# A change to a kernel

A Trainium2 kernel in raw Bass. Each change is traced through the code before it is run; then its result is given, and at the end why.

## The inputs

The reference program's inputs, by name, type and shape:

~~~text
x: float32 [32, 128, 512]
ctx_2048: float32 [32, 128, 512]
L0_attn_Wq: float32 [512, 512]
L0_attn_Wk: float32 [512, 512]
L0_attn_Wv: float32 [512, 512]
L0_attn_Wo: float32 [512, 512]
L0_xattn_gamma: float32 []
L0_ffn_w1: float32 [2048, 512]
L0_ffn_b1: float32 [2048]
L0_ffn_ln_g: float32 [2048]
L0_ffn_ln_b: float32 [2048]
L0_ffn_w2: float32 [512, 2048]
L0_ffn_b2: float32 [512]
~~~

## The kernel

This version passes the check below. Parts that the changes do not touch are left out, as marked.

~~~python
from contextlib import ExitStack
import concourse.bass as bass
import numpy as np
from concourse import mybir
F32 = mybir.dt.float32
F32R = mybir.dt.float32r
BF16 = mybir.dt.bfloat16
I16 = mybir.dt.int16
ALU = mybir.AluOpType
ACT = mybir.ActivationFunctionType
AX = mybir.AxisListType
P = 128
S = 128
D = 512
KC = D // P
NH = 16
DH = D // NH
HPC = P // DH
XH = 8
# ... lines 20 to 45 left out
def self_attention(nc, ctx, tiles, NB, t_in, scratch, w_stage, w_abs, spare, psum, sems):
# ... lines 47 to 74 left out
    neg_max = sb("neg_max", [P, HPC, KC])
# ... lines 76 to 268 left out
    def scalar(act):
        for n in range(4):
            act.wait_ge(w_ld[n], 16)
            dst = w_hi[:, :, n * D:(n + 1) * D] if n < 3 else wo_hi[:, :, :]
            act.activation(dst, stage[n][:, :, :], ACT.Copy).then_inc(w_hi_done, 1)
        def query(b):
# ... lines 275 to 277 left out
            act.activation(q_raw[:, :], q_ps[:, :], ACT.Copy,
                           scale=float(1.0 / np.sqrt(np.float32(DH)))).then_inc(q_raw_done, 1)
        def values(b):
# ... lines 281 to 283 left out
            act.activation(v[:, :, :, :].rearrange("p c j d -> p (c j d)"), v_ps[:, :], ACT.Copy).then_inc(
                v_done, 1)
        def q_transposed(b):
# ... lines 287 to 290 left out
            act.activation(qT[:, :, :], q_ps[:, :].rearrange("p (c n) -> p c n", c=KC), ACT.Copy).then_inc(
                qT_done, 1)
        def k_transposed(b):
            act.wait_ge(k_tr, b + 1)
            act.activation(kT[:, :, :], k_ps[:, :].rearrange("p (c n) -> p c n", c=KC), ACT.Copy).then_inc(
                kT_done, 1)
        def exponentials(b, j):
# ... lines 298 to 300 left out
            for c in range(KC):
                last = act.activation(prob[:, j, c, :], s_ps[j][:, c * P:(c + 1) * P], ACT.Exp,
                                      bias=neg_max[:, j, c:c + 1], accum_out=den[:, j, c:c + 1])
            last.then_inc(exp_done, 1)
        def prob_transposed(b, j):
# ... lines 306 to 308 left out
            act.activation(probT[:, j, :, :], s_ps[j][:, :].rearrange("p (c n) -> p c n", c=KC), ACT.Copy).then_inc(
                pT_act, 1)
        def out_high(b):
# ... lines 312 to 314 left out
            act.activation(oT_hi[:, :, :], o_ps[:, :].rearrange("p (c n) -> p c n", c=KC), ACT.Copy).then_inc(
# ... lines 316 to 353 left out
    def vector(dve, begin):
# ... lines 355 to 378 left out
        def maxima(b, j):
# ... lines 380 to 382 left out
            dve.tensor_reduce(neg_max[:, j, :], s_ps[j][:, :].rearrange("p (c n) -> p c n", c=KC), AX.X, ALU.max,
# ... lines 384 to 472 left out
        def transpose(src, dst, done):
            for c in range(KC):
                last = pe.transpose(dst[:, c * P:(c + 1) * P], src[:, c * P:(c + 1) * P], ident[:, :])
            last.then_inc(done, 1)
# ... lines 477 to 549 left out
def cross_attention(nc, ctx, NB, t_in, scratch, psum, sems, weights):
    XG = XH // 2
    PAIRS = XH * KC // 2
# ... lines 553 to 567 left out
    smax = [sb(f"smax{g}", [P, 2, 2, KC]) for g in range(2)]
    neg_max = [sb(f"neg_max{g}", [XG * KC, P]) for g in range(2)]
    max_part = [sb(f"max_part{g}", [XG * KC, PARTS, P], F32R) for g in range(2)]
# ... lines 571 to 575 left out
    m_ps = [m_all[:, 2 * i:2 * i + 2, :] for i in range(2)]
# ... lines 577 to 586 left out
    neg_done = sems["neg_done"]
# ... lines 588 to 602 left out
    def after(s, p):
        return s + p, 1 - p
# ... lines 605 to 617 left out
    def sync(sp):
        def load_stacks(s, p, g):
# ... lines 620 to 622 left out
            def part_rows(src, e, part, n):
                rows_of = src[bass.ds(b * (PARTS * P) + part * P, n * P), :].rearrange(
                    "(r h) q -> r h q", h=XH)
                return rows_of[:, XG * g + 2 * e:XG * g + 2 * e + 2, :]
# ... lines 627 to 662 left out
        def step(s, p, first, last, load):
# ... lines 664 to 670 left out
            if load:
                for e in range(2):
                    sp.wait_ge(score_done[e], PAIRS * t + PAIRS // 2)
# ... lines 674 to 678 left out
            if load:
                for e in range(2):
                    sp.wait_ge(score_done[e], PAIRS * t + PAIRS)
# ... lines 682 to 693 left out
            if t == 1:
                load_den(NB - 2)
            if t == 2:
                store_rden(NB - 2)
                store_heads(NB - 1, 0)
            if t == 3:
                store_heads(NB - 1, 1)
            if t == 4:
                load_den(NB - 1)
            if t == 6:
                store_rden(NB - 1)
        return begin, main, rest
    def ones(pool):
        n = 0
        for c in (cs[0][0], cs[0][1], cs[1][0], cs[1][1]):
            for e in range(2):
                pool.memset(c[HALF * e + 32:HALF * (e + 1), :, :].bitcast(F32), 1.0).then_inc(ones_done, 1)
                n += 1
                pool.wait_ge(ones_done, n)
        for v in vT:
            pool.memset(v[:, :, :, XD:2 * XD], 1.0).then_inc(ones_done, 1)
            n += 1
            pool.wait_ge(ones_done, n)
    def gpsimd(pool):
        def values(s, p, first=False):
            b = 2 * s + p
            pool.wait_ge(cT_ld, 16 * b + 16)
            if not first:
                pool.wait_ge(av_done, STEPS * (b - 1))
            pool.sem_inc(pool_passed, 1)
            pool.tensor_scalar(vT[p][:, :, :, 0:XD], cT_in[:, :, :].rearrange("p c (h d) -> p c h d", h=XH),
                               1.0, 0.0, ALU.mult, ALU.add).then_inc(vT_done, 1)
        def store_max(s, p, g, first=False):
            at = 4 * (2 * s + p) + 2 * g
            pool.wait_ge(neg_done, 2 * (2 * s + p) + g + 1)
            if not first:
                s_before, p_before = before(s, p)
                pool.wait_ge(max_ld[p_before][g], 16 * MAX_LOADS * s_before + 16 * MAX_LOADS)
            pool.sem_inc(pool_passed, 1)
            pool.tensor_scalar(max_part[g][:, 0, :], neg_max[g][:, :], 1.0, 0.0, ALU.mult, ALU.add).then_inc(
                part_done, 1)
            pool.wait_ge(part_done, at + 1)
            pool.tensor_tensor(max_part[g][:, 1, :], neg_max[g][:, :], max_part[g][:, 0, :].bitcast(F32),
                               ALU.subtract).then_inc(part_done, 1)
            pool.wait_ge(part_done, at + 2)
            pool.sem_inc(pool_passed, 1)
            for e in range(2):
                for j in range(PARTS):
                    row = HALF * e + STACK + j
                    pool.dma_start(xs[p][g][row:row + 1, :, :].rearrange("r h q -> r (h q)").bitcast(F32),
                                   max_part[g][2 * KC * e:2 * KC * (e + 1), j, :].bitcast(F32)).then_inc(max_ld[p][g], 16)
        def begin(k):
            if k == 0:
                values(0, 0, first=True)
            if k == 1:
                store_max(0, 0, 0, first=True)
        def step(s, p, first, last):
            store_max(s, p, 1, first=first)
            if not last:
                values(*after(s, p), first=first)
            weights["of"].prepare(pool, 4 * s + 2 * p)
            if not last:
                store_max(*after(s, p), 0)
                weights["of"].prepare(pool, 4 * s + 2 * p + 1)
        def main():
            for n in ("part_st", "cpart_st"):
                pool.wait_ge(sems[n], 16 * PARTS * NB)
            pool.wait_ge(sems["x1_st"], 16 * NB)
            weights["of"].constants(pool)
            for s in range(NB // 2):
                step(s, 0, s == 0, False)
                step(s, 1, False, s == NB // 2 - 1)
        return begin, main
    def scalar(act):
        def copy_heads(b, g, first=False):
            act.wait_ge(av_done, STEPS * b + KC * (g + 1))
            if not first:
                act.wait_ge(heads_st[g], 16 * b)
            act.activation(heads[g][:, :], av_ps[:, :], ACT.Copy).then_inc(heads_done, 1)
        def evict_max(b, g, first=False):
# ... lines 774 to 797 stand in the diff
        evict_max(0, 0, first=True)
        pairs(act, pair)
        copy_heads(NB - 1, 1)
    def vector(dve):
        def pair_max(b, u):
            slot, qc = divmod(u, KC)
            g, j = divmod(slot, 2)
            dve.wait_ge(max_score, PAIRS * b + u + 1)
            dve.tensor_reduce(smax[g][:, :, j, qc], m_ps[u % 2][:, :, :], AX.X, ALU.max,
                              negate=True).then_inc(max_done, 1)
        def reciprocals(b, first=False):
            dve.wait_ge(den_ld, 32 * b + 32)
            dve.reciprocal(rcp[:, :], den[:, :]).then_inc(rden_done, 1)
            dve.wait_ge(rden_done, 2 * b + 2)
            if not first:
                dve.wait_ge(rden_st, 16 * b)
            dve.tensor_scalar(rden[:, :], rcp[:, :], gamma[:, 0:1], None, ALU.mult).then_inc(rden_done, 1)
        def begin(u, to):
            while u < to:
                pair_max(0, u)
                u += 1
        def step(s, p, first, second, last):
            t = 2 * s + p
            for n in range(STEPS):
                if n == 5 and not first:
                    reciprocals(t - 1, first=second)
                if not last:
                    for j in range(2):
                        pair_max(t + 1, 2 * n + j)
        def pair(s, first, last):
            step(s, 0, first, False, False)
            weights["of"].scale(dve, s)
            if not last:
                step(s, 1, False, first, False)
        def main():
            dve.memset(rcp[:, :], 0.0).then_inc(rden_done, 1)
            dve.wait_ge(rden_done, 1)
            dve.wait_ge(const_ld, 32)
            pairs(dve, pair, apart=(weights["of"].SCALE_PAIR,))
        def rest(t):
            if t == 2:
                reciprocals(NB - 2)
            if t == 6:
                reciprocals(NB - 1)
        return begin, main, rest
    def tensor(pe):
        def max_unit(s, p, u, first=False, after_mt=None):
            b = 2 * s + p
            slot, qc = divmod(u, KC)
            g, j = divmod(slot, 2)
            if u % (PAIRS // 2) == 0:
                pe.wait_ge(stack_ld[p][g], 16 * STACK_LOADS * s + 16 * STACK_LOADS)
            if not (first and u < 2):
                pe.wait_ge(max_done, PAIRS * b + u - 1)
            if after_mt is not None:
                pe.wait_ge(neg_done, after_mt)
            for e in range(2):
                last = pe.matmul(m_ps[u % 2][:, e, :], xs[p][g][half(e, STACK), j, qc * P:(qc + 1) * P],
                                 cs[p][g][half(e, STACK), j, :], start=True, stop=True)
# ... lines 857 to 863 stand in the diff
            g, lc = divmod(n, KC)
            if part == (1 if lc == 0 else 0):
                pe.wait_ge(exp_done, UNITS * b + XG * n + XG)
                if n == 0:
                    pe.wait_ge(vT_done, b + 1)
                if lc == 0 and not (first and g == 0):
                    pe.wait_ge(heads_done, 2 * b + g)
            if lc == 0:
                if part == 0:
                    return
                cols = slice(0, D)
            else:
                cols = slice(part * D // 2, (part + 1) * D // 2)
            for h in range(XG):
                e, j = divmod(h, 2)
                last = pe.matmul(av_ps[2 * XD * h:2 * XD * (h + 1), cols], vT[p][:, lc, XG * g + h, :],
                                 prob[(XG * n + 2 * j + e) % 8][:, cols], start=(lc == 0),
                                 stop=(lc == KC - 1 and part == 1))
            if part == 1:
                last.then_inc(av_done, 1)
        def score(s, p, u, halves, first):
            t = 2 * s + p
            n, j = divmod(u, 2)
            g, lc = divmod(n, KC)
            if u % (PAIRS // 2) == 0:
                pe.wait_ge(max_ld[p][g], 16 * MAX_LOADS * s + 16 * MAX_LOADS)
            free = UNITS * t + 2 * u + halves[-1] - 2
            if free > 0:
                pe.wait_ge(exp_done, free)
            for e in halves:
                pe.matmul(e_ps[bank_of(UNITS * t + 2 * u + e)][:, :], cs[p][g][half(e), j, lc * P:(lc + 1) * P],
                          xs[p][g][half(e), j, :], start=True, stop=True).then_inc(score_done[e], 1)
        def step(s, p, first, second, last):
            t = 2 * s + p
            def attended(n, part):
                if n:
                    products(s, p, n - 1, part, first=first)
                elif not first:
# ... lines 902 to 919 stand in the diff
        def begin(u, to):
            if u == 0:
# ... lines 922 to 930 stand in the diff
            pairs(pe, pair)
            for part in range(2):
                products(NB // 2 - 1, 1, STEPS - 1, part)
        return begin, main
    return late, ones, (sync, gpsimd, scalar, vector, tensor), xs[1][1]
def feed_forward(nc, ctx, NB, t_in, scratch, stage, w_abs, psum, sems, out):
    N1 = F // D
    B1_ROWS = 3
    RING = 6
    def sb(name, shape, dt=F32):
        return ctx.enter_context(nc.sbuf_tensor("c_" + name, shape, dt))
    def sem(name):
        return ctx.enter_context(nc.semaphore("c_" + name))
    w1 = sb("w1", [P, KC, F], BF16)
    w2 = sb("w2", [P, FC, D], BF16)
    w_total = sb("w_total", [P, 2, P])
    w_mean = sb("w_mean", [P, 2])
    w_scale = sb("w_scale", [P, 2])
    ident = sb("ident", [P, P])
    ident_b = sb("ident_b", [P, P], BF16)
    b1_rows = sb("b1_rows", [B1_ROWS, F], F32R)
    ln_g = sb("ln_g", [P, F])
    ln_b = sb("ln_b", [P, F])
    b2 = sb("b2", [P, D])
    neg_half = sb("neg_half", [P, 1])
    magic_low = sb("magic_low", [P, 1])
    neg_low = sb("neg_low", [P, 1])
    head = sb("head", [P, D])
    rden = sb("rden", [P, D])
    x1 = sb("x1", [P, D])
    x2_head = sb("x2_head", [P, D])
    x2_sum = sb("x2_sum", [P, D])
    x2 = sb("x2", [P, D])
    up_bn = sb("up_bn", [P, 6])
    up_mv = sb("up_mv", [P, 2])
    up_var = sb("up_var", [P, 1])
    up_rstd = sb("up_rstd", [P, 1])
    up_max = sb("up_max", [P, 1])
    up_ratio = sb("up_ratio", [P, 1])
    up_ms = sb("up_ms", [P, 1])
    up_rms = sb("up_rms", [P, 1])
    up_top = sb("up_top", [P, 1])
    up_inv = sb("up_inv", [P, 1])
    up_q = sb("up_q", [P, 1])
    up_dq = sb("up_dq", [P, RING])
    up_undq = sb("up_undq", [P, 1])
    up_undq_part = sb("up_undq_part", [P, B1_ROWS], F32R)
    undqT = sb("undqT", [B1_ROWS, P], F32R)
    x2_rnd = sb("x2_rnd", [P, D])
    xqT = sb("xqT", [P, KC, P], BF16)
    h_even, square, ln_even, h_rnd = [stage[:, i * F:(i + 1) * F] for i in range(KC)]
    h_act = (h_even, sb("h_odd", [P, F])[:, :])
    h_ln = (ln_even, sb("ln_odd", [P, F])[:, :])
    mid_sum = sb("mid_sum", [P, 2])
    mid_neg = sb("mid_neg", [P, 2])
    mid_ss = sb("mid_ss", [P, 2])
    mid_var = sb("mid_var", [P, 1])
    mid_rstd = sb("mid_rstd", [P, 1])
    dn_ss = sb("dn_ss", [P, 1])
    dn_max = sb("dn_max", [P, 1])
    dn_ms = sb("dn_ms", [P, 1])
    dn_rms = sb("dn_rms", [P, 1])
    dn_top = sb("dn_top", [P, 1])
    dn_inv = sb("dn_inv", [P, 1])
    dn_q = sb("dn_q", [P, 1])
    dn_dq = sb("dn_dq", [P, 1])
    hqT = sb("hqT", [P, FC, P], BF16)
    x2_again = sb("x2_again", [P, D])
    x2_b2 = sb("x2_b2", [P, D])
    y_sum = sb("y_sum", [P, D])
    dn_bn = sb("dn_bn", [P, 6])
    dn_mv = sb("dn_mv", [P, 2])
    dn_var = sb("dn_var", [P, 1])
    dn_rstd = sb("dn_rstd", [P, 1])
    result = sb("result", [P, D])
    w_acc, w_tmp = [w2[:, FC // 2 * i:FC // 2 * (i + 1), :].rearrange("p a b -> p (a b)").bitcast(F32) for i in range(2)]
    b1_in = w_acc[0:1, :]
    b1_lo = w_tmp[0:1, :].bitcast(F32R)
    h_ps, (xqT_ps, *hqT_banks), y_ps = psum
    hqT_ps = [bank[:, :].bitcast(BF16) for bank in hqT_banks]
# ... lines 1011 to 1417 left out
    def scalar(act):
# ... lines 1419 to 1428 left out
        def xq_transposed(b):
# ... lines 1430 to 1434 left out
            act.activation(undqT[:, :], undqT_ps, ACT.Copy).then_inc(xqT_done, 1)
# ... lines 1436 to 1660 left out
    def tensor(pe):
# ... lines 1662 to 1664 left out
        pe.wait_ge(sems["neg_done"], 2 * NB)
# ... lines 1666 to 1727 left out
def decoder_layer(nc, NB, t_in, out):
# ... lines 1729 to 1738 left out
    with ExitStack() as ctx:
# ... lines 1740 to 1744 left out
        sems = {n: ctx.enter_context(nc.semaphore(n))
                for n in ("x1_st", "part_st", "cpart_st", "sum_done", "exp_done", "max_done", "neg_done", "heads_done",
                          "rden_done", "rden_st")}
        sems["heads_st"] = [ctx.enter_context(nc.semaphore(f"heads_st{g}")) for g in range(2)]
# ... lines 1749 to 1832 left out
~~~

## The check

Each version is built for the chip and then run in the instruction-level simulator with its race detector on. The run must end, and the outputs must be finite and agree with the reference within bounds. A version can fail by a data race, a semaphore race, a deadlock, NaN or inf, wrong values, a read of memory that it has not written, or a refusal by the build. The simulator fills memory that was never written with NaN and refuses most reads of bytes that still belong to an earlier tile.

## Change 1, to the kernel above

~~~diff
--- before.py
+++ after.py
@@ -774,24 +774,24 @@
             act.wait_ge(mt_done, 2 * b + g + 1)
             if not first:
                 act.wait_ge(part_done, 4 * b + 2 * g - 2)
-            act.activation(neg_max[g][:, :], m_ps[0][0:XG * KC, 0, 0:P], ACT.Copy).then_inc(neg_done, 1)
+            act.activation(neg_max[g][:, :], m_ps[1][0:XG * KC, 0, 0:P], ACT.Copy).then_inc(neg_done, 1)
         def step(t, first, second=False, last=False):
             for n in range(STEPS):
                 for j in range(XG):
                     k = XG * n + j
+                    if j == 0 and n == 1 and not first:
+                        copy_heads(t - 1, 1, first=second)
+                    if j == 0 and n == 5:
+                        copy_heads(t, 0, first=first)
                     act.wait_ge(score_done[k % 2], PAIRS * t + k // 2 + 1)
                     if j == 0 and not (first and n < 2):
                         act.wait_ge(av_done, STEPS * t + n - 1)
                     act.activation(prob[k % 8][:, :], e_ps[bank_of(UNITS * t + k)][:, :], ACT.Exp, scale=0.25).then_inc(
                         exp_done, 1)
-                    if j == 0 and n == 1 and not first:
-                        copy_heads(t - 1, 1, first=second)
-                    if j == 0 and n == 5:
-                        copy_heads(t, 0, first=first)
-                if n == 0:
-                    evict_max(t, 1, first=first)
-                if n == 4 and not last:
-                    evict_max(t + 1, 0)
+                    if j == 1 and n == 0:
+                        evict_max(t, 1, first=first)
+                    if j == 1 and n == 4 and not last:
+                        evict_max(t + 1, 0)
         def pair(s, first, last):
             step(2 * s, first)
             step(2 * s + 1, False, second=first, last=last)
@@ -857,7 +857,7 @@
             last.then_inc(max_score, 1)
         def transpose_max(s, p, g, beside):
             pe.wait_ge(max_done, beside)
-            pe.transpose(m_ps[0][0:XG * KC, 0, 0:P], smax[g][:, :, :, :].rearrange("p e b c -> p (e b c)"),
+            pe.transpose(m_ps[1][0:XG * KC, 0, 0:P], smax[g][:, :, :, :].rearrange("p e b c -> p (e b c)"),
                          ident[:, :]).then_inc(mt_done, 1)
         def products(s, p, n, part, first=False):
             b = 2 * s + p
@@ -902,18 +902,21 @@
                     products(*before(s, p), STEPS - 1, part)
             for n in range(STEPS):
                 score(s, p, 2 * n, (0, 1), first)
-                for j in range(2):
-                    if not last:
-                        u = 2 * n + j
-                        max_unit(*after(s, p), u, after_mt={2: 2 * t + 2, 10: 2 * t + 3}.get(u))
-                    if j == 0:
-                        attended(n, 0)
-                    score(s, p, 2 * n + 1, (j,), first)
-                attended(n, 1)
+                if not last:
+                    max_unit(*after(s, p), 2 * n)
+                attended(n, 0)
                 if n == 0:
-                    transpose_max(s, p, 1, PAIRS * (t + 1) + (0 if last else 1))
+                    transpose_max(s, p, 1, PAIRS * (t + 1))
                 if n == 4 and not last:
-                    transpose_max(*after(s, p), 0, PAIRS * (t + 1) + 9)
+                    transpose_max(*after(s, p), 0, PAIRS * (t + 1) + 8)
+                score(s, p, 2 * n + 1, (0,), first)
+                if not last:
+                    max_unit(*after(s, p), 2 * n + 1, after_mt={1: 2 * t + 2, 9: 2 * t + 3}.get(2 * n + 1))
+                if n % KC == 1:
+                    attended(n, 1)
+                score(s, p, 2 * n + 1, (1,), first)
+                if n % KC != 1:
+                    attended(n, 1)
         def pair(s, first, last):
             step(s, 0, first, False, False)
             step(s, 1, False, first, last)
@@ -922,9 +925,9 @@
                 pe.wait_ge(ones_done, 10)
                 pe.wait_ge(const_ld, 32)
             while u < to:
-                max_unit(0, 0, u, first=True, after_mt=1 if u == 10 else None)
-                if u == 9:
-                    transpose_max(0, 0, 0, 9)
+                max_unit(0, 0, u, first=True, after_mt=1 if u == 9 else None)
+                if u == 8:
+                    transpose_max(0, 0, 0, 8)
                 u += 1
         def main():
             pe.wait_ge(sems["sum_done"], NB)
~~~

### Trace

1. Hunks in order.
 - `evict_max`: the source moves from `m_ps[0][0:16, 0, 0:P]` to `m_ps[1][...]`.
 - Scalar `step`: both `copy_heads` calls move in front of the j == 0 exponential. Both `evict_max` calls move to just after the j == 1 exponential.
 - `transpose_max`: the destination moves to `m_ps[1]`.
 - Tensor `step`: new order of `max_unit`, `transpose_max`, `score` and `attended`. Thresholds become `PAIRS*(t+1)` and `PAIRS*(t+1)+8`, and `after_mt` sits at units 1 and 9.
 - `begin`: transpose after u == 8 with threshold 8, and `after_mt=1` at u == 9.

2. Numbers. `XG=4`, `PAIRS=16`. The products index n runs over 2 groups × 4 chunks with `XG*n+XG` exponentials, so `STEPS=8` and `UNITS=32` fit. `m_ps[i]` is slices 2i and 2i+1 of `m_all`. Each slice takes a 512-column matmul, so each is one bank, and `m_ps[0]` and `m_ps[1]` share none. `score` waits `exp_done >= k-2` for unit k, which frees unit k-3's bank.

3. Does the group 1 transpose overwrite live maxima? In step t, n=0 the queue holds unit 0 of t+1 (`m_ps[0]`), then the transpose into `m_ps[1]`. The last reader of `m_ps[1]` is `pair_max(t, 15)`, which brings `max_done` to 16(t+1), exactly the new threshold. The same count completes `smax[1]` for t (units 8..15). For t=0 the value is 16. The vector engine may still read unit 0 in `m_ps[0]`, but that is other banks, so no collision. The old `+1` protected `m_ps[0]` and is no longer needed.

4. Does the next writer of `m_ps[1]` wait for the eviction? Unit 1 of t+1 has `after_mt` 2t+2. `neg_done` counts: `evict_max(0,0)` gives 1, `evict_max(t,1)` gives 2t+2, `evict_max(t+1,0)` gives 2t+3. So unit 1 starts only after the read has finished. Unit 1's own wait, `PAIRS*b+u-1` = 16(t+1), also holds.

5. Group 0 transpose, n=4. It follows unit 8 (`m_ps[0]`) and waits 16(t+1)+8, so `pair_max` of unit 7, the last reader of `m_ps[1]`, is complete and `smax[0]` holds units 0..7. Unit 9 then waits 2t+3. In `begin` the same pattern uses 8 and 1. In the final step no `max_unit` is issued and the transpose waits 16·NB, which vector reaches in its previous step.

6. Is `smax` overwritten before its transpose has read it? `pair_max(t+1, 8)` is the first rewrite of `smax[1]` and waits for `max_score` from unit 8, queued behind the group 1 transpose. The Trainium skill's TensorE page says MATMULs start and complete in program order, and a transpose is a MATMUL with transpose mode. `smax[0]` is next rewritten for t+2, unit 0, later still.

7. Scalar against tensor at n=0: can they block each other? Scalar does exponentials k=0,1 and then `evict_max(t,1)`, which waits `mt_done` 2t+2. The transpose is issued after scores 0 and 1 and before score 2, and depends on finished vector work and on `attended(0,0)`, whose exponentials belong to t-1. Unit 1 waits for that eviction, already next on scalar. Score 3 needs `exp_done` 32t+1. `evict_max(t,1)` also waits `part_done` 4t, which is the second increment of `store_max` for (t-1,1), since 4(t-1)+2+2 = 4t. This closes.

8. Moved `copy_heads(t-1,1)`, now before k=4. It waits `av_done` 8t, made by `products(t-1, 7, 1)` in `attended(0,1)`, last in PE's n=0. Everything in front needs at most exponentials 0,1 and the eviction, all ahead of the copy on scalar. PE n=1 then issues scores 4,5 and 6 (6 needs 32t+4, satisfied by k=0..3). `attended(1,1)` is `products(t,0,1)` with lc=0: it waits `exp_done` 32t+4 and `heads_done` 2t. The copy supplies 2t without needing k=4. No cycle. Its early place before score 7 withholds only k=7, which scalar reaches later.

9. Moved `copy_heads(t,0)`, before k=20. It waits `av_done` 8t+4 from `attended(4,1)`. In front of that on PE: scores 16..19 (largest `exp_done` need 32t+17), the transpose, unit 9 needing 2t+3, and `products(t,3,0)` needing 32t+16. Scalar has issued k=0..19 and `evict_max(t+1,0)` after k=17; that eviction needs a transpose queued before score 18. At n=5 `attended(5,0)` returns for lc=0, and `attended(5,1)` waits 32t+20 and `heads_done` 2t+1. Both are supplied before k=20. At n=1 and 5, `attended(n,0)` does nothing, so the order of products is the same as before.

10. Is `av_ps` or `prob` raced by the earlier product? The lc=0 product restarts `av_ps` only after the matching `heads_done`. `prob[k % 8]` is rewritten at k=4n after `av_done` 8t+n-1, meaning products n-2 are complete. For n=1, first trip, slots 4..7 are fresh. The chain is intact.

11. Do the stores behind `heads_st` wait on later scores? The printed sync lines wait for 16t+8 and 16t+16. Before k=20 scores can reach unit 22 only, as 8 pairs are long past and 16 not reached with either order. Moving one exponential crosses no threshold. The placement of the steady `store_heads` is left out.

12. Does the vector side stall the transposes? `reciprocals` sits at n=5, after pairs 0..9, and `scale` sits between steps. The group 1 threshold now excludes pair 0 of t+1, so for odd t it no longer depends on the `scale` just before vector's step t. The group 0 threshold needs only pair 7, n=3.

13. `begin(u, to)`: unit 9 now needs `neg_done` 1, formerly unit 10, and that comes from scalar's first cross instruction. If a call ended exactly at 10 with more self-attention PE work behind it, scalar could not get there. The callers are left out, so nothing printed shows such a split.

14. Successor use of the banks: `feed_forward` tensor has `pe.wait_ge(sems["neg_done"], 2 * NB)`, which covers the final eviction from `m_ps[1]` too. Operands are legal: scalar reads PSUM at partitions 0..15, and the transpose output keeps its shape and dtype.

15. Weighing. The riskiest access is the transpose into `m_ps[1]` beside units 1 and 9. It is closed by `max_done` at 16(t+1) and +8 before it, and by `after_mt` 2t+2 and 2t+3 behind it. The reordered waits form no cycle. The unseen split of `begin` is the remaining doubt. The forecast is that the version passes.

Verdict before the run: it passes the check (chance of passing: 86 in 100).

### Result

The version passed the check. It also gave the right result on a Trainium2 chip.

## Why change 1 passed

A near version deadlocked:

~~~text
DeadlockException: Deadlock detected!
simulate(): machine quiescent with 43 timeline(s) still parked — deadlock:
  core 0 I-13452: parked on SemWait { wait: SyncWait { sync_type: semaphore, id: 122, ant_name: Some("b_max_score"), wait_mode: sem_ge_imm, wait_value: Some(18), wait_reg: None }, receive_overhead_ns: 7 }
  core 0 I-20571: parked on SemWait { wait: SyncWait { sync_type: semaphore, id: 106, ant_name: Some("neg_done"), wait_mode: sem_ge_imm, wait_value: Some(2), wait_reg: None }, receive_overhead_ns: 29 }
[cut]
~~~

From that version to this one:

~~~diff
--- before.py
+++ after.py
@@ -789,8 +789,8 @@
                     act.activation(prob[k % 8][:, :], e_ps[bank_of(UNITS * t + k)][:, :], ACT.Exp, scale=0.25).then_inc(
                         exp_done, 1)
-                if n == 0:
-                    evict_max(t, 1, first=first)
-                if n == 4 and not last:
-                    evict_max(t + 1, 0)
+                    if j == 1 and n == 0:
+                        evict_max(t, 1, first=first)
+                    if j == 1 and n == 4 and not last:
+                        evict_max(t + 1, 0)
         def pair(s, first, last):
             step(2 * s, first)
~~~

The easiest place to break was the new wait in front of maxima unit 1. In step t, `max_unit(*after(s, p), 2 * n + 1, after_mt={1: 2 * t + 2, ...})` holds PE until `neg_done` reaches 2t+2, and `score(s, p, 2 * n + 1, (1,), first)` is queued behind it. That score feeds exponential k=3. The increment comes from `evict_max(t, 1, ...)`. Under `if j == 1 and n == 0:` it follows k=1, which needs only scores already issued, so PE is released.

The near version had the eviction under `if n == 0:` after the j loop, so behind k=3. At t=0, k=3 waits for `score_done[1]` at 2. That score stands behind unit 1, unit 1 waits for `neg_done` at 2, and the eviction that raises it stands behind k=3. The message shows `neg_done` parked at 2 (I-20571, likely unit 1 on PE) and `b_max_score` at 18 (I-13452, likely `pair_max(1, 1)`, since 16+1+1 = 18). By the code, n=4 has the same shape with k=19, unit 9 and 2t+3; no run shows it.

The old kernel evicted after k=3 safely because its wait stood at unit 2, behind the score for k=3. The rule, read from the code and borne out by the message, is that an increment must not sit behind work that its waiter holds back.

The trace in hindsight. The forecast was right. Step 7 decided it: scalar does k=0 and 1, then the eviction, whose transpose is queued before score 2, so unit 1 waits for something "already next on scalar". Step 9 does the same for n=4, with the eviction after k=17. Neither names k=3 or k=19 as the exponentials that must stay behind the eviction, which is what the near version shows. Recounted: 16(t+1) and +8 for the transposes, 2t+2 and 2t+3 for `neg_done`, 8t and 8t+4 for the copies, 32t+17 for score 19; all hold. Steps 11 and 13 rested on left-out lines, the steady `store_heads` and the callers of `begin`; the passing run closes both for the checker, and the right result on the chip agrees.

To carry over. When a wait is moved earlier in one engine's queue, list the work now behind it, and check that the other engine issues the matching increment before anything that needs that work. Here the place of one eviction, after k=1 or after k=3, decides between a pass and a deadlock.
